# A change to a kernel

A Trainium2 kernel in Tile for eight cores. Each change is traced through the code before it is run; then its result is given, and at the end why.

## The inputs

From the reference program:

~~~python
kernel_name = 'mk_sandwich_d1_jaxref_r4_3aec03'
~~~

The reference program's inputs, by name, type and shape, before any split over the cores:

~~~text
L0_attn_x: bfloat16 [8, 512, 512]
L0_attn_W_DKV: bfloat16 [512, 128]
L0_attn_b_DKV: bfloat16 [128]
L0_attn_W_DQ: bfloat16 [512, 128]
L0_attn_b_DQ: bfloat16 [128]
L0_attn_W_UK: bfloat16 [128, 512]
L0_attn_b_UK: bfloat16 [512]
L0_attn_W_UV: bfloat16 [128, 512]
L0_attn_b_UV: bfloat16 [512]
L0_attn_W_UQ: bfloat16 [128, 512]
L0_attn_b_UQ: bfloat16 [512]
L0_attn_W_KR: bfloat16 [512, 32]
L0_attn_b_KR: bfloat16 [32]
L0_attn_W_QR: bfloat16 [512, 32]
L0_attn_b_QR: bfloat16 [32]
L0_attn_W_O: bfloat16 [512, 512]
L0_attn_b_O: bfloat16 [512]
L0_ffn_router_weight: bfloat16 [16, 512]
L0_ffn_e_bias: bfloat16 [16]
L0_ffn_w_up: bfloat16 [16, 512, 256]
L0_ffn_w_down: bfloat16 [16, 256, 512]
L0_ffn_shared_up: bfloat16 [512, 1024]
L0_ffn_shared_down: bfloat16 [1024, 512]
~~~

## The kernel

This version passes the check below.

~~~python
import math
import numpy as np
import concourse.bass as bass
from concourse import mybir
F32 = mybir.dt.float32
BF16 = mybir.dt.bfloat16
F16 = mybir.dt.float16
I32 = mybir.dt.int32
U32 = mybir.dt.uint32
ACT = mybir.ActivationFunctionType
ALU = mybir.AluOpType
AX = mybir.AxisListType
MESH = ("core_a", "core_b", "hbm")
def input_shard_spec():
    return {"L0_attn_x": (MESH, None, None)}
def _rope_table():
    pos = np.arange(512, dtype=np.float32)[:, None]
    div = np.exp(np.arange(0, 32, 2, dtype=np.float32) * np.float32(-math.log(10000.0) / 32))
    pe = np.zeros((512, 32), dtype=np.float32)
    pe[:, 0::2] = np.sin(pos * div)
    pe[:, 1::2] = np.cos(pos * div)
    return pe
def kernel(tc, ins, outs):
    nc = tc.nc
    out = outs[0]
    g = {k[3:]: v for k, v in ins.items()}
    x = g["attn_x"]
    import ml_dtypes
    ident_np = np.eye(128, dtype=np.float32)
    identf_d = nc.inline_tensor(ident_np, name="identf")
    identb_d = nc.inline_tensor(ident_np.astype(ml_dtypes.bfloat16), name="identb")
    pe_np = np.tile(_rope_table().T, (4, 1)).astype(np.float32)
    pe_np[32:96] = 0.0
    pe_d = nc.inline_tensor(pe_np, name="pet")
    i16 = np.arange(16, dtype=np.float32)
    consts = np.concatenate([i16[:4], i16, 32 * i16 + 1, 480 - 32 * i16, np.ones(16)])
    iot_d = nc.inline_tensor(np.tile(consts[None], (128, 1)).astype(np.float32), name="iotas")
    slot_d = nc.inline_tensor(np.tile(np.arange(1, 1025)[None], (128, 1)).astype(np.float16), name="slots")
    tri_d = nc.inline_tensor(np.triu(np.ones((128, 128)), 1).astype(ml_dtypes.bfloat16), name="tri")
    from contextlib import ExitStack
    es = ExitStack()
    with es:
        W = es.enter_context(tc.sbuf_pool(name="W", bufs=1))
        S = es.enter_context(tc.sbuf_pool(name="S", bufs=1))
        R = es.enter_context(tc.sbuf_pool(name="R", bufs=2))
        R1 = es.enter_context(tc.sbuf_pool(name="R1", bufs=1))
        PS = es.enter_context(tc.psum_pool(name="PS", bufs=2))
        PA = es.enter_context(tc.psum_pool(name="PA", bufs=4))
        xs = ExitStack()
        X = xs.enter_context(tc.sbuf_pool(name="X", bufs=1))
        ats = ExitStack()
        A = ats.enter_context(tc.sbuf_pool(name="A", bufs=1))
        Q = ats.enter_context(tc.sbuf_pool(name="Q", bufs=3))
        def big(dt=F32):
            return PS.tile([128, 1024], dt, name="big")
        def acc(dt=F32):
            return PA.tile([128, 512], dt, name="acc")
        nc.scalar.preload_act_table_set("natural_log_exp_and_others")
        xt = X.tile([128, 4, 512], BF16, name="xt")
        xv = x[:, :, :].rearrange("b (t p) d -> p (b t) d", p=128)
        identb = W.tile([128, 128], BF16, name="identb_s")
        nc.gpsimd.dma_start(out=identb[:], in_=identb_d[:, :])
        for t in range(4):
            (nc.sync, nc.scalar)[t % 2].dma_start(out=xt[:, t, :], in_=xv[:, t, :])
        def wload(name, kt, n, eng, pool=None):
            t = (pool or W).tile([128, kt, n], BF16, name="w_" + name)
            eng.dma_start(out=t[:], in_=g[name][:, :].rearrange("(k p) n -> p k n", p=128))
            return t
        wkr0 = wload("attn_W_KR", 4, 32, nc.sync, A)
        wqr0 = wload("attn_W_QR", 4, 32, nc.sync, A)
        wdkv = wload("attn_W_DKV", 4, 128, nc.scalar, A)
        wdq = wload("attn_W_DQ", 4, 128, nc.sync, A)
        NB = 24
        bias_rows = A.tile([NB, 128], BF16, name="bias_rows")
        nc.vector.memset(bias_rows[:], 0.0)
        for r0, nm in ((20, "attn_b_DKV"), (21, "attn_b_DQ")):
            nc.gpsimd.dma_start(out=bias_rows[r0:r0 + 1, :], in_=g[nm][:].unsqueeze(0))
        for r0, nm in ((22, "attn_b_KR"), (23, "attn_b_QR")):
            nc.gpsimd.dma_start(
                out=bias_rows[r0:r0 + 1, :].rearrange("o (j c) -> o j c", c=32),
                in_=g[nm][:].unsqueeze(0).unsqueeze(0).broadcast_to([1, 4, 32]),
            )
        for r0, nm in ((0, "attn_b_UK"), (8, "attn_b_UQ")):
            nc.gpsimd.dma_start(out=bias_rows[r0:r0 + 8, 32:96], in_=g[nm][:].rearrange("(r c) -> r c", c=64))
        nc.gpsimd.dma_start(out=bias_rows[16:20, :], in_=g["attn_b_UV"][:].rearrange("(r c) -> r c", c=128))
        wukp = A.tile([128, 8, 128], BF16, name="wukp")
        wuqp = A.tile([128, 8, 128], BF16, name="wuqp")
        for w_, nm in ((wukp, "attn_W_UK"), (wuqp, "attn_W_UQ")):
            nc.gpsimd.memset(w_[:], 0.0)
            w0 = wload(nm, 1, 512, nc.scalar, A)
            nc.gpsimd.tensor_copy(w_[:, :, 32:96], w0[:, 0, :].rearrange("p (i c) -> p i c", c=64))
        pet = A.tile([128, 512], F32, name="pet_s")
        nc.sync.dma_start(out=pet[:], in_=pe_d[:, :])
        wuv = wload("attn_W_UV", 1, 512, nc.sync, A)
        wo = wload("attn_W_O", 4, 512, nc.sync, X)
        bo = X.tile([1, 512], BF16, name="bo")
        nc.gpsimd.dma_start(out=bo[:], in_=g["attn_b_O"][:].unsqueeze(0))
        rw = A.tile([16, 512], BF16, name="rw")
        nc.gpsimd.dma_start(out=rw[:], in_=g["ffn_router_weight"][:, :])
        eb = W.tile([128, 16], BF16, name="eb")
        nc.gpsimd.dma_start(out=eb[:], in_=g["ffn_e_bias"][:].unsqueeze(0).broadcast_to([128, 16]))
        iot = W.tile([128, 68], F32, name="iot")
        nc.gpsimd.dma_start(out=iot[:], in_=iot_d[:, :])
        slots = W.tile([128, 1024], F16, name="slots")
        nc.gpsimd.dma_start(out=slots[:], in_=slot_d[:, :])
        tri = W.tile([128, 128], BF16, name="tri_s")
        nc.gpsimd.dma_start(out=tri[:], in_=tri_d[:, :])
        identf = W.tile([128, 128], F32, name="identf_s")
        nc.gpsimd.dma_start(out=identf[:], in_=identf_d[:, :])
        wsu = wload("ffn_shared_up", 4, 1024, nc.sync)
        wsd = wload("ffn_shared_down", 8, 512, nc.sync)
        wall = W.tile([128, 16, 2048], BF16, name="wall")
        for e in range(16):
            nc.sync.dma_start(out=wall[:, e, 0:1024].rearrange("p (k i) -> p k i", k=4), in_=g["ffn_w_up"][e, :, :].rearrange("(k p) i -> p k i", p=128))
            nc.sync.dma_start(out=wall[:, e, 1024:2048].rearrange("p (k h) -> p k h", k=2), in_=g["ffn_w_down"][e, :, :].rearrange("(k p) h -> p k h", p=128))
        ones_row = W.tile([1, 128], BF16, name="ones_row")
        nc.vector.memset(ones_row[:], 1.0)
        onesb = W.tile([128, 128], BF16, name="onesb")
        nc.vector.memset(onesb[:], 1.0)
        onesf = W.tile([128, 1], F32, name="onesf")
        nc.vector.memset(onesf[:], 1.0)
        epsT = W.tile([128, 1], F32, name="epsT")
        nc.vector.memset(epsT[:], 1e-5)
        wkr = A.tile([128, 4, 4, 32], BF16, name="wkr")
        wqr = A.tile([128, 4, 4, 32], BF16, name="wqr")
        nc.vector.tensor_copy(wkr[:], wkr0[:].unsqueeze(2).broadcast_to([128, 4, 4, 32]))
        nc.vector.tensor_copy(wqr[:], wqr0[:].unsqueeze(2).broadcast_to([128, 4, 4, 32]))
        def ln_coef(mv, n, tag):
            rs = R.tile([128, n], F32, name="rs" + tag)
            nc.scalar.activation(rs[:], mv[:, :, 1], ACT.Ln, bias=epsT[:], scale=1.0)
            nc.scalar.activation(rs[:], rs[:], ACT.Exp, scale=-0.5)
            nm = R.tile([128, n], F32, name="nm" + tag)
            nc.vector.scalar_tensor_tensor(nm[:], mv[:, :, 0], -1.0, rs[:], ALU.mult, ALU.mult)
            return rs, nm
        def stats(mv, i, src, tag):
            st = R.tile([128, 6], F32, name="st" + tag)
            nc.vector.bn_stats(st[:], src)
            nc.vector.bn_aggr(mv[:, i, :], st[:])
        xnT = A.tile([128, 4, 512], BF16, name="xnT")
        for t in range(4):
            mv = R.tile([128, 1, 2], F32, name="mva")
            stats(mv, 0, xt[:, t, :], "a")
            rs, nm = ln_coef(mv, 1, "a")
            xn = Q.tile([128, 512], BF16, name="xn")
            nc.vector.tensor_scalar(xn[:], xt[:, t, :], rs[:], nm[:], ALU.mult, ALU.add)
            pt = acc(BF16)
            for k in range(4):
                nc.tensor.transpose(pt[:, 128 * k:128 * k + 128], xn[:, 128 * k:128 * k + 128], identb[:])
            nc.scalar.copy(xnT[:, :, 128 * t:128 * t + 128], pt[:].rearrange("p (k c) -> p k c", k=4))
        pb = acc()
        nc.tensor.matmul(pb[:, 0:NB], lhsT=bias_rows[:], rhs=identb[0:NB, 0:NB], start=True, stop=True)
        bcol = W.tile([128, NB], F32, name="bcol")
        nc.vector.tensor_copy(bcol[:], pb[:, 0:NB])
        kr = A.tile([128, 512], BF16, name="kr")
        qr = A.tile([128, 512], BF16, name="qr")
        kS = A.tile([128, 8, 512], BF16, name="kS")
        qS = A.tile([128, 8, 512], BF16, name="qS")
        for w, dst, bi in ((wkr, kr, 22), (wqr, qr, 23)):
            p = acc()
            for k in range(4):
                nc.tensor.matmul(p[:], lhsT=w[:, k].rearrange("p j c -> p (j c)"), rhs=xnT[:, k, :], start=(k == 0), stop=(k == 3))
            nc.vector.scalar_tensor_tensor(dst[:], p[:], bcol[:, bi:bi + 1], pet[:], ALU.add, ALU.mult)
        ckv = A.tile([128, 512], BF16, name="ckv")
        cq = A.tile([128, 512], BF16, name="cq")
        for w, dst, bi in ((wdkv, ckv, 20), (wdq, cq, 21)):
            p = acc()
            for k in range(4):
                nc.tensor.matmul(p[:], lhsT=w[:, k, :], rhs=xnT[:, k, :], start=(k == 0), stop=(k == 3))
            nc.scalar.activation(dst[:], p[:], ACT.Identity, bias=bcol[:, bi:bi + 1])
        def kq(pi):
            for w, src, dst, b0, rp in ((wukp, ckv, kS, 0, kr), (wuqp, cq, qS, 8, qr)):
                p = acc()
                nc.tensor.matmul(p[:], lhsT=w[:, pi, :], rhs=src[:], start=True, stop=True)
                nc.vector.scalar_tensor_tensor(dst[:, pi, :], p[:], bcol[:, b0 + pi:b0 + pi + 1], rp[:], ALU.add, ALU.add)
        vA = [A.tile([128, 16, 33], BF16, name=f"v{i}") for i in range(4)]
        def vproj(kt):
            p = acc()
            nc.tensor.matmul(p[:], lhsT=ckv[:, 128 * kt:128 * kt + 128], rhs=wuv[:, 0, :], start=True, stop=True)
            nc.vector.tensor_copy(vA[kt][:, :, 0:32], p[:].rearrange("p (h c) -> p h c", c=32))
            nc.vector.memset(vA[kt][:, :, 32:33], 1.0)
        isq = 1.0 / math.sqrt(32.0)
        ctxT = [X.tile([128, 512], BF16, name=f"ctx{i}") for i in range(4)]
        rall = S.tile([128, 64], F32, name="rall")
        def finish_ctx(av, hg, half):
            a3 = av[:, 0:264].rearrange("p (q c) -> p q c", c=33)
            rc = rall[:, 32 * half + 8 * hg:32 * half + 8 * hg + 8]
            nc.vector.reciprocal(rc, a3[:, :, 32])
            cn = Q.tile([128, 2, 128], BF16, name="cn")
            nc.vector.tensor_tensor(
                cn[:].rearrange("p q (h c) -> p (q h) c", c=32), a3[:, :, 0:32],
                rc.unsqueeze(2).broadcast_to([128, 8, 32]), ALU.mult)
            yield
            pt = acc(BF16)
            for q in range(2):
                nc.tensor.transpose(pt[:, 128 * q:128 * q + 128], cn[:, q, :], identb[:])
            nc.vector.tensor_scalar(ctxT[hg][:, 256 * half:256 * half + 256], pt[:, 0:256], bcol[:, 16 + hg:17 + hg], None, ALU.add)
        def scores(i):
            half, pi, kp = i // 16, (i % 16) // 2, i % 2
            sc = big()
            for kk in range(2):
                kt = 2 * kp + kk
                for j in range(2):
                    nc.tensor.matmul(
                        sc[:, 512 * j + 256 * kk:512 * j + 256 * kk + 256],
                        lhsT=kS[64 * j:64 * j + 64, pi, 128 * kt:128 * kt + 128],
                        rhs=qS[64 * j:64 * j + 64, pi, 256 * half:256 * half + 256],
                        start=True, stop=True, tile_position=(64 * j, 0))
            P = Q.tile([128, 1024], BF16, name="P")
            nc.scalar.activation(P[:], sc[:], ACT.Exp, scale=isq)
            return P
        def values(i, P, av):
            pi, kp = (i % 16) // 2, i % 2
            hg, pr_ = pi // 2, pi % 2
            for kk in range(2):
                kt = 2 * kp + kk
                for j in range(2):
                    hl = 2 * pr_ + j
                    for q in range(2):
                        c0 = 33 * (4 * q + hl)
                        b0 = 512 * j + 256 * kk + 128 * q
                        nc.tensor.matmul(
                            av[:, c0:c0 + 33], lhsT=P[:, b0:b0 + 128], rhs=vA[kt][:, 4 * hg + hl, :],
                            start=(pr_ == 0 and kt == 0 and j == 0 and q == 0),
                            stop=(pr_ == 1 and kt == 3 and j == 1 and q == 1))
        def attn_max(hg, half):
            av = acc()
            for hl in range(4):
                pi, j = 2 * hg + hl // 2, hl % 2
                for q in range(2):
                    t = 2 * half + q
                    sc = acc()
                    nc.tensor.matmul(sc[:], lhsT=qS[64 * j:64 * j + 64, pi, 128 * t:128 * t + 128],
                                     rhs=kS[64 * j:64 * j + 64, pi, :], start=True, stop=True, tile_position=(64 * j, 0))
                    nb = Q.tile([128, 1], F32, name="nb")
                    nc.vector.tensor_reduce(nb[:], sc[:], AX.X, ALU.max)
                    nc.vector.tensor_scalar(nb[:], nb[:], -isq, None, ALU.mult)
                    P = Q.tile([128, 1024], BF16, name="P")
                    nc.scalar.activation(P[:, 0:512], sc[:], ACT.Exp, scale=isq, bias=nb[:])
                    pt = acc(BF16)
                    for kt in range(4):
                        nc.tensor.transpose(pt[:, 128 * kt:128 * kt + 128], P[:, 128 * kt:128 * kt + 128], identb[:])
                    PT = Q.tile([128, 512], BF16, name="xn")
                    nc.vector.tensor_copy(PT[:], pt[:])
                    c0 = 33 * (4 * q + hl)
                    for kt in range(4):
                        nc.tensor.matmul(av[:, c0:c0 + 33], lhsT=PT[:, 128 * kt:128 * kt + 128], rhs=vA[kt][:, 4 * hg + hl, :],
                                         start=(hl == 0 and q == 0 and kt == 0), stop=(hl == 3 and q == 1 and kt == 3))
            for _ in finish_ctx(av, hg, half):
                pass
        zr = S.tile([128, 4, 512], F32, name="zr")
        nmz = S.tile([128, 4], F32, name="nmz")
        xnTb = S.tile([128, 4, 512], BF16, name="xnTb")
        xn2b = S.tile([128, 4, 512], BF16, name="xn2b")
        D = [None, None]
        s8 = [S.tile([128, 2, 8], F32, name=f"s8{i}") for i in range(2)]
        w12 = [S.tile([128, 2, 2], F32, name=f"w12{i}") for i in range(2)]
        ems = [S.tile([128, 2, 16], F32, name=f"em{i}") for i in range(2)]
        ens = [S.tile([128, 2, 16], F32, name=f"en{i}") for i in range(2)]
        cwrs = [S.tile([128, 2, 16], F32, name=f"cwr{i}") for i in range(2)]
        ecs = [S.tile([1, 16], I32, name=f"ecs{i}") for i in range(2)]
        rwT = W.tile([128, 4, 16], BF16, name="rwT")
        def router_weights():
            pr = acc()
            for k in range(4):
                nc.tensor.matmul(pr[:, 16 * k:16 * k + 16], lhsT=rw[:, 128 * k:128 * k + 128], rhs=identb[0:16, 0:16], start=True, stop=True)
            nc.vector.tensor_copy(rwT[:].rearrange("p k e -> p (k e)"), pr[:, 0:64])
        los_of = {}
        def post_attn(half):
            t0 = 2 * half
            late = half == 1
            mv = R.tile([128, 2, 2], F32, name="mvb")
            ps = []
            for i in range(2):
                t = t0 + i
                p = acc()
                for k in range(4):
                    nc.tensor.matmul(p[:], lhsT=ctxT[k][:, 128 * t:128 * t + 128], rhs=wo[:, k, :], start=(k == 0), stop=False)
                    if k == 1 and not late:
                        yield
                nc.tensor.matmul(p[:], lhsT=ones_row[:], rhs=bo[:], start=False, stop=True)
                if not late:
                    stats(mv, i, p[:], "b")
                ps.append(p)
                yield
            if late:
                for i in range(2):
                    stats(mv, i, ps[i][:], "b")
            rs, nm = ln_coef(mv, 2, "b")
            nc.vector.tensor_copy(nmz[:, t0:t0 + 2], nm[:])
            yield
            if not late:
                yield
            mv = R.tile([128, 2, 2], F32, name="mvc")
            for i in range(2):
                t = t0 + i
                nc.vector.scalar_tensor_tensor(zr[:, t, :], ps[i][:], rs[:, i:i + 1], xt[:, t, :], ALU.mult, ALU.add)
                if i == 0 and not late:
                    yield
            for i in range(2):
                stats(mv, i, zr[:, t0 + i, :], "c")
            yield
            rs, nm = ln_coef(mv, 2, "c")
            yield
            if not late:
                yield
            los = []
            xns = []
            for i in range(2):
                t = t0 + i
                if late:
                    nc.scalar.activation(xn2b[:, t, :], zr[:, t, :], ACT.Identity, scale=rs[:, i:i + 1], bias=nm[:, i:i + 1])
                xn2 = R.tile([128, 512], F32, name="xn2")
                nc.vector.tensor_scalar(xn2[:], zr[:, t, :], rs[:, i:i + 1], nm[:, i:i + 1], ALU.mult, ALU.add)
                xns.append(xn2)
                if not late:
                    nc.gpsimd.tensor_copy(xn2b[:, t, :], xn2[:])
            if not late:
                yield
            for i in range(2):
                t = t0 + i
                xn2 = xns[i]
                lo = R.tile([128, 512], BF16, name="lo")
                nc.vector.tensor_tensor(lo[:], xn2[:], xn2b[:, t, :], ALU.subtract)
                los.append(lo)
            los_of[half] = los
        def logits(half):
            t0 = 2 * half
            late = half == 1
            los = los_of[half]
            xloT = R1.tile([128, 4, 256], BF16, name="xloT")
            for part in range(2):
                pts = []
                for i in range(2):
                    t = t0 + i
                    src = los[i][:] if part else xn2b[:, t, :]
                    pt = acc(BF16)
                    pts.append(pt)
                    for k in range(4):
                        nc.tensor.transpose(pt[:, 128 * k:128 * k + 128], src[:, 128 * k:128 * k + 128], identb[:])
                for i, pt in enumerate(pts):
                    t = t0 + i
                    dst = xloT[:, :, 128 * i:128 * i + 128] if part else xnTb[:, :, 128 * t:128 * t + 128]
                    pv = pt[:].rearrange("p (k c) -> p k c", k=4)
                    nc.scalar.copy(dst, pv)
                yield
            pl = acc()
            for i in range(2):
                for part in range(2):
                    for k in range(4):
                        src = xloT[:, k, 128 * i:128 * i + 128] if part else xnTb[:, k, 128 * (t0 + i):128 * (t0 + i) + 128]
                        nc.tensor.matmul(pl[:, 16 * i:16 * i + 16], lhsT=src, rhs=rwT[:, k, :],
                                         start=(i == 0 and part == 0 and k == 0), stop=(i == 1 and part == 1 and k == 3))
            yield
            en = ens[half]
            nc.scalar.activation(en[:].rearrange("p i e -> p (i e)"), pl[:, 0:32], ACT.Exp, scale=-1.0)
        def route(half):
            en = ens[half]
            sg = R.tile([128, 2, 16], F32, name="sg")
            nc.vector.tensor_scalar(en[:], en[:], 1.0, None, ALU.add)
            nc.vector.reciprocal(sg[:], en[:])
            sb = R.tile([128, 8, 4], F32, name="sb")
            nc.vector.tensor_tensor(sb[:].rearrange("p (i g) e -> p i (g e)", i=2), sg[:], eb[:].unsqueeze(1).broadcast_to([128, 2, 16]), ALU.add)
            yield
            s6 = R.tile([128, 8, 6], F32, name="s6")
            nc.vector.tensor_tensor(s6[:, :, 0:3], sb[:, :, 0:3], sb[:, :, 1:4], ALU.add)
            nc.vector.tensor_tensor(s6[:, :, 3:5], sb[:, :, 0:2], sb[:, :, 2:4], ALU.add)
            nc.vector.tensor_tensor(s6[:, :, 5:6], sb[:, :, 0:1], sb[:, :, 3:4], ALU.add)
            gs = R.tile([128, 2, 8], F32, name="gs")
            nc.vector.memset(gs[:, :, 4:8], -1e30)
            nc.vector.tensor_reduce(gs[:, :, 0:4], s6[:].rearrange("p (i g) c -> p i g c", i=2), AX.X, ALU.max)
            gi = R.tile([128, 2, 8], U32, name="gi")
            ei = R.tile([128, 2, 8], U32, name="ei")
            gx = R.tile([128, 2, 8], F32, name="gx")
            gm = R.tile([128, 2, 4], F32, name="gm")
            g2 = R.tile([128, 2, 4], F32, name="g2")
            ms = R.tile([128, 2, 16], F32, name="ms")
            em = ems[half]
            e2 = R.tile([128, 2, 16], F32, name="e2")
            def top2(vals, idx, io, n, hot, hot2):
                for i in range(2):
                    nc.vector.max(gx[:, i, :], vals[:, i, :])
                    nc.vector.max_index(idx[:, i, :], gx[:, i, :], vals[:, i, :])
                idf = R.tile([128, 2, 2], F32, name="idf")
                nc.vector.tensor_copy(idf[:], idx[:, :, 0:2])
                iob = io.unsqueeze(1).broadcast_to([128, 2, n])
                nc.vector.tensor_tensor(hot[:], iob, idf[:, :, 0:1].broadcast_to([128, 2, n]), ALU.is_equal)
                nc.vector.tensor_tensor(hot2[:], iob, idf[:, :, 1:2].broadcast_to([128, 2, n]), ALU.is_equal)
                nc.vector.tensor_tensor(hot[:], hot[:], hot2[:], ALU.add)
            yield
            top2(gs, gi, iot[:, 0:4], 4, gm, g2)
            nc.vector.tensor_tensor(ms[:].rearrange("p i (g e) -> p (i g) e", e=4), sb[:],
                                    gm[:].rearrange("p i g -> p (i g)").unsqueeze(2).broadcast_to([128, 8, 4]), ALU.mult)
            top2(ms, ei, iot[:, 4:20], 16, em, e2)
            yield
            wg = R.tile([128, 2, 16], F32, name="wg")
            nc.vector.tensor_tensor(wg[:], em[:], sg[:], ALU.mult)
            ws = R.tile([128, 2], F32, name="ws")
            nc.vector.tensor_reduce(ws[:], wg[:], AX.X, ALU.add)
            nc.vector.tensor_scalar(ws[:], ws[:], 1e-20, None, ALU.add)
            nc.vector.reciprocal(ws[:], ws[:])
            cwr = cwrs[half]
            nc.vector.tensor_tensor(cwr[:], wg[:], ws[:].unsqueeze(2).broadcast_to([128, 2, 16]), ALU.mult)
            nc.vector.tensor_scalar(cwr[:], cwr[:], 1e-18, None, ALU.max)
            nc.scalar.activation(cwr[:], cwr[:], ACT.Ln)
            nc.scalar.activation(cwr[:], cwr[:], ACT.Exp, scale=0.5)
            yield
            emb = R.tile([128, 2, 16], BF16, name="emb")
            nc.vector.tensor_copy(emb[:], em[:])
            pd = acc()
            nc.tensor.matmul(pd[:, 32:48], lhsT=onesb[:], rhs=emb[:, 0, :], start=True, stop=False)
            nc.tensor.matmul(pd[:, 32:48], lhsT=onesb[:], rhs=emb[:, 1, :], start=False, stop=False)
            nc.tensor.matmul(pd[:, 0:16], lhsT=tri[:], rhs=emb[:, 0, :], start=False, stop=False)
            nc.tensor.matmul(pd[:, 16:32], lhsT=tri[:], rhs=emb[:, 1, :], start=False, stop=False)
            nc.tensor.matmul(pd[:, 16:32], lhsT=onesb[:], rhs=emb[:, 0, :], start=False, stop=True)
            pos = R.tile([128, 2, 16], F32, name="pos")
            nc.vector.tensor_copy(pos[:].rearrange("p i e -> p (i e)"), pd[:, 0:32])
            nn = R.tile([128, 16], F32, name="nn")
            nc.vector.tensor_scalar(nn[:], pd[:, 32:48], 1.0 / 32, -0.515625, ALU.mult, ALU.add)
            nc.vector.tensor_scalar(nn[:], nn[:], 12582912.0, None, ALU.add)
            nc.vector.tensor_scalar(nn[:], nn[:], 12582912.0, 0.0, ALU.subtract, ALU.max)
            oc = R.tile([128, 16], F32, name="oc")
            nc.vector.tensor_tensor_scan(oc[:], iot[:, 52:68], nn[:], 0.0, ALU.mult, ALU.add)
            yield
            dl = R.tile([128, 16], F32, name="dl")
            nc.vector.tensor_tensor(dl[:], oc[:], nn[:], ALU.subtract)
            nc.vector.scalar_tensor_tensor(dl[:], dl[:], 32.0, iot[:, 36:52], ALU.mult, ALU.add)
            gp = R.tile([128, 2, 16], F32, name="gp")
            nc.vector.scalar_tensor_tensor(gp[:], pos[:], 31.5, dl[:].unsqueeze(1).broadcast_to([128, 2, 16]), ALU.is_ge, ALU.mult)
            sm = R.tile([128, 2, 16], F32, name="sm")
            nc.vector.tensor_tensor(sm[:], pos[:], iot[:, 20:36].unsqueeze(1).broadcast_to([128, 2, 16]), ALU.add)
            nc.vector.tensor_tensor(sm[:], sm[:], gp[:], ALU.add)
            nc.vector.tensor_tensor(sm[:], sm[:], em[:], ALU.mult)
            s8h, w12h = s8[half], w12[half]
            for i in range(2):
                nc.vector.max(s8h[:, i, :], sm[:, i, :])
            le = R1.tile([1, 16, 16], F32, name="le")
            nc.vector.tensor_tensor(le[:], oc[0:1, :].unsqueeze(1).broadcast_to([1, 16, 16]),
                                    iot[0:1, 4:20].unsqueeze(2).broadcast_to([1, 16, 16]), ALU.is_le)
            ef = R.tile([1, 16], F32, name="ef")
            nc.vector.tensor_reduce(ef[:], le[:], AX.X, ALU.add)
            nc.vector.tensor_scalar(ecs[half][:], ef[:], 15.0, None, ALU.min)
            yield
            yield
            wq = R.tile([128, 16], F32, name="wq")
            for i in range(2):
                for j in range(2):
                    nc.vector.scalar_tensor_tensor(wq[:], sm[:, i, :], s8h[:, i, j:j + 1], cwr[:, i, :], ALU.is_equal, ALU.mult, accum_out=w12h[:, i, j:j + 1])
            D[half] = R1.tile([128, 2, 1024], BF16, name="D")
            for i in range(2):
                D2 = R1.tile([128, 1024], BF16, name="D2")
                nc.vector.tensor_scalar(D[half][:, i, :], slots[:], s8h[:, i, 0:1], w12h[:, i, 0:1], ALU.is_equal, ALU.mult)
                nc.vector.tensor_scalar(D2[:], slots[:], s8h[:, i, 1:2], w12h[:, i, 1:2], ALU.is_equal, ALU.mult)
                nc.vector.tensor_tensor(D[half][:, i, :], D[half][:, i, :], D2[:], ALU.add)
        def loop():
            kq(0)
            kq(1)
            vproj(0)
            fillers = []
            Ps = {0: scores(0), 1: scores(1)}
            for i in range(32):
                half, pi, kp = i // 16, (i % 16) // 2, i % 2
                if pi % 2 == 0 and kp == 0:
                    av = acc()
                if i == 0:
                    for kt in range(1, 4):
                        vproj(kt)
                    router_weights()
                values(i, Ps.pop(i), av)
                if i + 2 < 32:
                    Ps[i + 2] = scores(i + 2)
                if half == 0 and kp == 0 and pi + 2 < 8:
                    kq(pi + 2)
                for f in list(fillers):
                    if next(f, 0) is not None and f in fillers:
                        fillers.remove(f)
                if pi % 2 == 1 and kp == 1:
                    f = finish_ctx(av, pi // 2, half)
                    next(f)
                    fillers.insert(0, f)
                    if pi == 7 and half == 0:
                        in_range(0)
                        fillers.append(post_attn(0))
                yield
            for f in fillers:
                for _ in f:
                    pass
        def in_range(half):
            okr = R.tile([128, 32], F32, name="okr")
            rh = rall[:, 32 * half:32 * half + 32]
            nc.vector.tensor_scalar(okr[:], rh, 1e-30, None, ALU.is_ge)
            nc.vector.scalar_tensor_tensor(okr[:], rh, 1e20, okr[:], ALU.is_le, ALU.mult, accum_out=okc[:, half:half + 1])
        okc = S.tile([128, 2], F32, name="okc")
        for f in loop():
            pass
        in_range(1)
        pf = acc()
        nc.tensor.matmul(pf[0:1, 0:1], lhsT=okc[:, 0:1], rhs=onesf[:, 0:1], start=True, stop=False)
        nc.tensor.matmul(pf[0:1, 0:1], lhsT=okc[:, 1:2], rhs=onesf[:, 0:1], start=False, stop=True)
        flag = S.tile([1, 1], I32, name="flag")
        nc.vector.tensor_scalar(flag[:], pf[0:1, 0:1], 8191.5, None, ALU.is_lt)
        rv = nc.values_load(flag[:], min_val=0, max_val=1)
        with tc.If(rv != 0, preferred_fallthrough_block=False):
            for half in range(2):
                for hg in range(4):
                    attn_max(hg, half)
            for _ in post_attn(0):
                pass
        ats.close()
        def drain(*gens):
            gens = list(gens)
            while gens:
                for f in list(gens):
                    if next(f, 0) is not None:
                        gens.remove(f)
        gB = post_attn(1)
        next(gB)
        next(gB)
        lg = logits(0)
        drain(lg)
        with tc.high_priority():
            drain(route(0))
        drain(gB)
        xs.close()
        M = es.enter_context(tc.sbuf_pool(name="M", bufs=1))
        M2 = es.enter_context(tc.sbuf_pool(name="M2", bufs=2))
        NR = 15
        RG = es.enter_context(tc.sbuf_pool(name="RG", bufs=NR))
        ring = {}
        queue = []
        def pump(limit):
            while queue and len(ring) < limit:
                half, c = queue.pop(0)
                ev = nc.sync.value_load(ecs[half][0:1, c:c + 1], min_val=0, max_val=15)
                r = RG.tile([128, 2048], BF16, name="ring")
                nc.sync.dma_start(out=r[:], in_=wall[:, bass.ds(ev, 1), :].rearrange("p o f -> p (o f)"))
                ring[half, c] = r
        def wchunk(half, ch):
            return wall[:, ch, :] if ch < 16 else ring[half, ch - 16][:]
        def shared_up(half, ash):
            for m in range(4):
                p = acc()
                for mm in range(2):
                    for k in range(4):
                        c0 = 128 * (2 * m + mm)
                        nc.tensor.matmul(p[:, 256 * mm:256 * mm + 256], lhsT=wsu[:, k, c0:c0 + 128],
                                         rhs=xnTb[:, k, 256 * half:256 * half + 256], start=(k == 0), stop=(k == 3))
                r = M2.tile([128, 512], BF16, name="r")
                nc.scalar.activation(r[:], p[:], ACT.Relu)
                nc.scalar.activation(ash[:, 2 * m:2 * m + 2, :].rearrange("p m n -> p (m n)"), r[:], ACT.Square)
                yield
        def shared_down(ash, accum):
            for i in range(2):
                for m in range(8):
                    nc.tensor.matmul(accum[:, 512 * i:512 * i + 512], lhsT=ash[:, m, 128 * i:128 * i + 128], rhs=wsd[:, m, :], start=(m == 0), stop=False)
                yield
        def moe(half, accum):
            DwT = M.tile([128, 8, 256], BF16, name="DwT")
            xgs = {}
            def dispatch(sh):
                xg = xgs[sh] = M2.tile([128, 4, 512], BF16, name="xg")
                for k in range(4):
                    p = acc()
                    for i in range(2):
                        nc.tensor.matmul(p[:], lhsT=xn2b[:, 2 * half + i, 128 * k:128 * k + 128], rhs=D[half][:, i, 512 * sh:512 * sh + 512], start=(i == 0), stop=(i == 1))
                    if k < 3:
                        nc.scalar.copy(xg[:, k, :], p[:])
                    else:
                        nc.vector.tensor_copy(xg[:, k, :], p[:])
            dispatch(0)
            yield
            dispatch(1)
            yield
            for sp in range(4):
                pt = acc(BF16)
                for st in range(2):
                    for i in range(2):
                        s0 = 256 * sp + 128 * st
                        nc.tensor.transpose(pt[:, 256 * st + 128 * i:256 * st + 128 * i + 128], D[half][:, i, s0:s0 + 128], identb[:])
                nc.vector.tensor_scalar(DwT[:, 2 * sp:2 * sp + 2, :].rearrange("p s n -> p (s n)"), pt[:], 0.0, None, ALU.is_gt)
                if sp % 2:
                    yield
            for sp in (0, 1, 2, 3):
                    sh, s2 = sp // 2, sp % 2
                    xg = xgs[sh]
                    ncol = 8 if sp < 3 else 7
                    pu = acc()
                    for cc in range(ncol):
                        w = wchunk(half, 8 * sp + cc)
                        for m in range(2):
                            for k in range(4):
                                nc.tensor.matmul(pu[:, 256 * m + 32 * cc:256 * m + 32 * cc + 32],
                                                 lhsT=w[:, 256 * k + 128 * m:256 * k + 128 * m + 128],
                                                 rhs=xg[:, k, 256 * s2 + 32 * cc:256 * s2 + 32 * cc + 32],
                                                 start=(k == 0), stop=(k == 3))
                    r = M2.tile([128, 2, 256], BF16, name="r2")
                    a = M2.tile([128, 2, 256], BF16, name="r2a")
                    nw = 32 * ncol
                    nc.scalar.activation(r[:, :, 0:nw], pu[:].rearrange("p (m n) -> p m n", m=2)[:, :, 0:nw], ACT.Relu)
                    nc.vector.tensor_tensor(a[:, :, 0:nw], r[:, :, 0:nw], r[:, :, 0:nw], ALU.mult)
                    yield
                    for st in range(2):
                        n4 = min(4, ncol - 4 * st)
                        py = acc()
                        for kk in range(2):
                            for c4 in range(n4):
                                w = wchunk(half, 8 * sp + 4 * st + c4)
                                nc.tensor.matmul(py[32 * c4:32 * c4 + 32, :], lhsT=a[:, kk, 128 * st + 32 * c4:128 * st + 32 * c4 + 32],
                                                 rhs=w[:, 1024 + 512 * kk:1536 + 512 * kk], start=(kk == 0), stop=(kk == 1), tile_position=(0, 32 * c4))
                        for c4 in range(n4):
                            ring.pop((half, 8 * sp + 4 * st + c4 - 16), None)
                        pump(NR - 4)
                        y = M2.tile([128, 512], BF16, name="y")
                        if st:
                            nc.scalar.copy(y[0:32 * n4, :], py[0:32 * n4, :])
                        else:
                            nc.vector.tensor_copy(y[0:32 * n4, :], py[0:32 * n4, :])
                        yield
                        last = sp == 3 and st == 1
                        for i in range(2):
                            nc.tensor.matmul(accum[:, 512 * i:512 * i + 512], lhsT=DwT[0:32 * n4, 2 * sp + st, 128 * i:128 * i + 128], rhs=y[0:32 * n4, :], start=False, stop=last)
        ov = out[:, :, :].rearrange("r (t p) d -> t p r d", p=128)
        def final(half, accum):
            t0 = 2 * half
            for i in range(2):
                t = t0 + i
                mv = R.tile([128, 1, 2], F32, name="mvd")
                p = accum[:, 512 * i:512 * i + 512]
                stats(mv, 0, p, "d")
                rs, nm = ln_coef(mv, 1, "d")
                nc.vector.tensor_tensor(nm[:], nm[:], nmz[:, t:t + 1], ALU.add)
                tmp = R.tile([128, 512], F32, name="xn2")
                nc.scalar.activation(tmp[:], p, ACT.Identity, bias=nm[:], scale=rs[:])
                yo = M2.tile([128, 512], BF16, name="yo")
                nc.vector.tensor_tensor(yo[:], tmp[:], zr[:, t, :], ALU.add)
                for c in range(2):
                    every = RG.tile([128, 2048], BF16, name="ring")
                    ev = every[:].rearrange("p (r f) -> p r f", r=8)
                    with tc.collective(replica_groups=[list(range(8))], shared_outs=[ev], sems=1) as cc:
                        (recv,) = cc.sems
                        inc = cc.remote_dma_broadcast_einops(ev, yo[:, 256 * c:256 * c + 256], remote_sem=recv, repeat="R p f -> S p R f")
                        cc.wait_inc(recv, inc, acquire=[ev])
                    nc.sync.dma_start(out=ov[t][:, :, 256 * c:256 * c + 256], in_=ev)
        def chain(*gens):
            for f in gens:
                yield from f
        queue += [(0, c) for c in range(15)]
        pump(NR)
        ash = M.tile([128, 8, 256], BF16, name="ash")
        accA = big()
        drain(shared_up(0, ash))
        drain(shared_down(ash, accA))
        def second():
            yield from logits(1)
            r1 = route(1)
            while True:
                with tc.high_priority():
                    if next(r1, 0) is not None:
                        return
                yield
        drain(second(), moe(0, accA))
        queue += [(1, c) for c in range(15)]
        pump(NR - 4)
        ash = M.tile([128, 8, 256], BF16, name="ash")
        accB = big()
        drain(shared_up(1, ash))
        drain(shared_down(ash, accB))
        final(0, accA)
        drain(moe(1, accB))
        final(1, accB)
~~~

## The check

Each version is built for the chip and then run in the instruction-level simulator with its race detector on. The run must end, and the outputs must be finite and agree with the reference within bounds. A version can fail by a data race, a semaphore race, a deadlock, NaN or inf, wrong values, a read of memory that it has not written, or a refusal by the build. The simulator fills memory that was never written with NaN and refuses most reads of bytes that still belong to an earlier tile. Tile gives a tile its slot at its first write; tiles of one tag take their slots in the order in which the code first writes them, while other ready work may be reordered; a deadlock over slots is found when the kernel is built.

## Change 1, to the kernel above

~~~diff
--- before.py
+++ after.py
@@ -46,6 +46,14 @@
         R1 = es.enter_context(tc.sbuf_pool(name="R1", bufs=1))
         PS = es.enter_context(tc.psum_pool(name="PS", bufs=2))
         PA = es.enter_context(tc.psum_pool(name="PA", bufs=4))
+        E1 = es.enter_context(tc.sbuf_pool(name="E1", bufs=1))
+        E2 = es.enter_context(tc.sbuf_pool(name="E2", bufs=2))
+        def drain(*gens):
+            gens = list(gens)
+            while gens:
+                for f in list(gens):
+                    if next(f, 0) is not None:
+                        gens.remove(f)
         xs = ExitStack()
         X = xs.enter_context(tc.sbuf_pool(name="X", bufs=1))
         ats = ExitStack()
@@ -445,7 +453,8 @@
             for i in range(2):
                 for j in range(2):
                     nc.vector.scalar_tensor_tensor(wq[:], sm[:, i, :], s8h[:, i, j:j + 1], cwr[:, i, :], ALU.is_equal, ALU.mult, accum_out=w12h[:, i, j:j + 1])
-            D[half] = R1.tile([128, 2, 1024], BF16, name="D")
+            if half == 1:
+                D[1] = R1.tile([128, 2, 1024], BF16, name="D")
             for i in range(2):
                 D2 = R1.tile([128, 1024], BF16, name="D2")
                 nc.vector.tensor_scalar(D[half][:, i, :], slots[:], s8h[:, i, 0:1], w12h[:, i, 0:1], ALU.is_equal, ALU.mult)
@@ -498,28 +507,42 @@
         nc.tensor.matmul(pf[0:1, 0:1], lhsT=okc[:, 1:2], rhs=onesf[:, 0:1], start=False, stop=True)
         flag = S.tile([1, 1], I32, name="flag")
         nc.vector.tensor_scalar(flag[:], pf[0:1, 0:1], 8191.5, None, ALU.is_lt)
+        D[0] = R1.tile([128, 2, 1024], BF16, name="D")
+        drain(logits(0))
+        drain(route(0))
         rv = nc.values_load(flag[:], min_val=0, max_val=1)
         with tc.If(rv != 0, preferred_fallthrough_block=False):
             for half in range(2):
                 for hg in range(4):
                     attn_max(hg, half)
-            for _ in post_attn(0):
-                pass
+            drain(post_attn(0))
+            drain(logits(0))
+            drain(route(0))
         ats.close()
-        def drain(*gens):
-            gens = list(gens)
-            while gens:
-                for f in list(gens):
-                    if next(f, 0) is not None:
-                        gens.remove(f)
+        def shared_up(half, ash):
+            for m in range(4):
+                p = acc()
+                for mm in range(2):
+                    for k in range(4):
+                        c0 = 128 * (2 * m + mm)
+                        nc.tensor.matmul(p[:, 256 * mm:256 * mm + 256], lhsT=wsu[:, k, c0:c0 + 128],
+                                         rhs=xnTb[:, k, 256 * half:256 * half + 256], start=(k == 0), stop=(k == 3))
+                r = E2.tile([128, 512], BF16, name="r")
+                nc.scalar.activation(r[:], p[:], ACT.Relu)
+                nc.scalar.activation(ash[:, 2 * m:2 * m + 2, :].rearrange("p m n -> p (m n)"), r[:], ACT.Square)
+                yield
+        def shared_down(ash, accum):
+            for i in range(2):
+                for m in range(8):
+                    nc.tensor.matmul(accum[:, 512 * i:512 * i + 512], lhsT=ash[:, m, 128 * i:128 * i + 128], rhs=wsd[:, m, :], start=(m == 0), stop=False)
+                yield
         gB = post_attn(1)
         next(gB)
         next(gB)
-        lg = logits(0)
-        drain(lg)
-        with tc.high_priority():
-            drain(route(0))
-        drain(gB)
+        ash = E1.tile([128, 8, 256], BF16, name="ash")
+        accA = big()
+        drain(gB, shared_up(0, ash))
+        drain(shared_down(ash, accA))
         xs.close()
         M = es.enter_context(tc.sbuf_pool(name="M", bufs=1))
         M2 = es.enter_context(tc.sbuf_pool(name="M2", bufs=2))
@@ -536,23 +559,6 @@
                 ring[half, c] = r
         def wchunk(half, ch):
             return wall[:, ch, :] if ch < 16 else ring[half, ch - 16][:]
-        def shared_up(half, ash):
-            for m in range(4):
-                p = acc()
-                for mm in range(2):
-                    for k in range(4):
-                        c0 = 128 * (2 * m + mm)
-                        nc.tensor.matmul(p[:, 256 * mm:256 * mm + 256], lhsT=wsu[:, k, c0:c0 + 128],
-                                         rhs=xnTb[:, k, 256 * half:256 * half + 256], start=(k == 0), stop=(k == 3))
-                r = M2.tile([128, 512], BF16, name="r")
-                nc.scalar.activation(r[:], p[:], ACT.Relu)
-                nc.scalar.activation(ash[:, 2 * m:2 * m + 2, :].rearrange("p m n -> p (m n)"), r[:], ACT.Square)
-                yield
-        def shared_down(ash, accum):
-            for i in range(2):
-                for m in range(8):
-                    nc.tensor.matmul(accum[:, 512 * i:512 * i + 512], lhsT=ash[:, m, 128 * i:128 * i + 128], rhs=wsd[:, m, :], start=(m == 0), stop=False)
-                yield
         def moe(half, accum):
             DwT = M.tile([128, 8, 256], BF16, name="DwT")
             xgs = {}
@@ -621,6 +627,7 @@
         ov = out[:, :, :].rearrange("r (t p) d -> t p r d", p=128)
         def final(half, accum):
             t0 = 2 * half
+            evs = [RG.tile([128, 2048], BF16, name="ring") for _ in range(4)]
             for i in range(2):
                 t = t0 + i
                 mv = R.tile([128, 1, 2], F32, name="mvd")
@@ -633,8 +640,7 @@
                 yo = M2.tile([128, 512], BF16, name="yo")
                 nc.vector.tensor_tensor(yo[:], tmp[:], zr[:, t, :], ALU.add)
                 for c in range(2):
-                    every = RG.tile([128, 2048], BF16, name="ring")
-                    ev = every[:].rearrange("p (r f) -> p r f", r=8)
+                    ev = evs[2 * i + c][:].rearrange("p (r f) -> p r f", r=8)
                     with tc.collective(replica_groups=[list(range(8))], shared_outs=[ev], sems=1) as cc:
                         (recv,) = cc.sems
                         inc = cc.remote_dma_broadcast_einops(ev, yo[:, 256 * c:256 * c + 256], remote_sem=recv, repeat="R p f -> S p R f")
@@ -645,10 +651,6 @@
                 yield from f
         queue += [(0, c) for c in range(15)]
         pump(NR)
-        ash = M.tile([128, 8, 256], BF16, name="ash")
-        accA = big()
-        drain(shared_up(0, ash))
-        drain(shared_down(ash, accA))
         def second():
             yield from logits(1)
             r1 = route(1)
@@ -660,10 +662,11 @@
         drain(second(), moe(0, accA))
         queue += [(1, c) for c in range(15)]
         pump(NR - 4)
-        ash = M.tile([128, 8, 256], BF16, name="ash")
+        ash = E1.tile([128, 8, 256], BF16, name="ash")
         accB = big()
         drain(shared_up(1, ash))
         drain(shared_down(ash, accB))
         final(0, accA)
+        pump(NR)
         drain(moe(1, accB))
         final(1, accB)
~~~

### Trace

1. Hunks in diff order.
 - Pools `E1` (bufs 1) and `E2` (bufs 2) open before `X`, and `drain` moves up.
 - `route` creates `D` only for half 1.
 - `D[0]` is created before the `If`. `logits(0)` and `route(0)` run before the `If`, and again inside it after `attn_max` and `post_attn(0)`.
 - `shared_up`/`shared_down` move up, and tag `r` goes from `M2` to `E2`.
 - `ash` and `accA` are created before `xs.close()`, with `drain(gB, shared_up(0, ash))`.
 - The old `shared_up` text, and the later `ash`/`accA` block, are removed.
 - `final` makes four `ring` tiles at its head.
 - The second `ash` comes from `E1`, and `pump(NR)` is added after `final(0, accA)`.

2. Space. `E1` is 8·256·2 = 4096 bytes and `E2` is 2·1024 = 2048, so 6144 in all. They now live during attention too, so that phase is totalled with 32-byte rounding.
 - `W`: 65536 (`wall`) + 16384 (`wsu`, `wsd`) + 2048 (`slots`) + 2144 of small tiles = 86112.
 - `S`: 8192 (`zr`) + 8192 (`xnTb`, `xn2b`) + 1440 = 17824.
 - `R`: about 5696 per set, twice, 11392.
 - `R1`: 2048 + 1024 + 4096 + 2048 = 9216.
 - `X`: 4096 + 4096 + 1024 + 4096 = 13312.
 - `A`: about 43904, of which `kS`/`qS` are 16384.
 - `Q`: 3·(1024 + 512 + 2048 + 32) = 10848.
 With 6144 the sum is 198752. The Trainium skill's SBUF page gives about 208 KiB usable. It fits by about 14 KiB.

3. The later phase: 86112 + 17824 + 11392 + 9216 + 6144 = 130688. `M` holds `DwT`, 4096. `M2` holds `xg` 4096, `r2` 1024, `r2a` 1024, `y` 1024, `yo` 1024, twice: 16384. `RG` is 15·4096 = 61440. The total is 212608, which leaves only about 200 bytes. Is that more than before? The old `M` carried `ash` (4096) and the old `M2` carried `r` (2·1024); exactly those 6144 bytes moved to `E1`/`E2`, and no other tag grew. The peak is unchanged to the byte. The pools still nest: `E1`/`E2` are entered before `xs`, so closing `ats` and then `xs` frees from the top.

4. Names. `drain` is first called after `in_range(1)` and is defined near the top. `shared_up` uses `acc`, `wsu`, `xnTb`, `E2`, all defined earlier. `drain` removes a generator when `next(f, 0)` returns 0, so bare yields keep it. `pump` still precedes its first call.

5. Does `logits(0)` before the `If` read written data? It reads `los_of[0]` and `xn2b[:, 0:2]`, from `post_attn(0)`. That generator is appended to `fillers` at i = 15, and `for f in fillers: for _ in f: pass` exhausts it at the end of `loop`. `rwT` was written at i = 0 by `router_weights()`. All are written.

6. Does `D[0]` have its first write outside the `If`? `D[0] = R1.tile(...)` is written by `nc.vector.tensor_scalar(D[half][:, i, :], slots[:], ...)` in the first `drain(route(0))`, before `values_load`. With `if half == 1:` the conditional run rewrites the same tile object, so a skipped branch leaves valid data. The same holds for `xnTb`, `ens[0]`, `cwrs[0]`, `s8[0]`, `w12[0]` and `ecs[0]`, all `S` tiles.

7. Is any tile first written in the `If` read after it? `post_attn(0)` in the branch makes new `lo` tiles and rebinds `los_of[0]`; the only later readers of `los_of[0]` are in the `logits(0)` of the same branch. After the branch `logits(1)` reads `los_of[1]`. No tile escapes the branch.

8. Is a rerun idempotent? `route` changes `en` in place (`en + 1`), so a second run on old `en` would be wrong. The branch runs `logits(0)` first, whose last activation rewrites `en` from `pl`. `s8h`, `w12h`, `cwr`, `ecs` are likewise overwritten, and `D` starts from a plain write. Closed.

9. Tag `D` has one slot. `D[1]` is written by `route(1)` while `moe(0)` is interleaved. In `drain(second(), moe(0, accA))`, `logits(1)` yields three times and `route` seven times before it writes `D`, so the write falls around the eleventh round. `moe(0)` reads `D[0]` in `dispatch(0)`, `dispatch(1)` and the four transposes, done by its fourth round. The readers come first in the code, and the release of `D[0]` does not need `D[1]`. No cycle.

10. PSUM slots. After two `next(gB)` calls, two `acc` banks hold `ps[0]` and `ps[1]`. Before that all earlier `acc` tiles have their last reader in the code (`pf` is read by the `flag` write). `shared_up` takes one `acc` per m: m = 0 and m = 1 take the other two, m = 2 needs one released. Its reader is the `Relu` activation of the m = 0 tile, which depends on nothing in `gB`. `gB` itself asks for no further `acc`. No cycle over four slots.

11. `accA = big()`. The `scores` tiles are all consumed by the end of `loop`, and `attn_max` uses `acc` only. `accA` occupies two banks, one per `512 * i`. `shared_down` starts each bank with `start=(m == 0)`, and each start clears a different 2 KiB bank, as the Trainium skill's PSUM page describes the zero region. Nothing else writes these banks until `moe(0)` adds with `start=False`. `accB` takes the second slot.

12. `shared_up` packs two groups into one bank. The mm = 0 group finishes its k = 3 before mm = 1 starts; the clear removes bits, not data, per the same page. The reader comes after both.

13. Is `ash` safe with one slot? The second `ash` is first written by `shared_up(1, ash)`, after the last `lhsT=ash` read of the first `shared_down`. The tile wait covers it.

14. Ring counts. `moe(0)` pops c = 0..7 at sp = 2 and 8..14 at sp = 3, so `ring` is empty. `pump(NR - 4)` loads (1,0)..(1,10), 11 tiles. `final(0)` creates four `evs`, written in the order `2 * i + c` = 0, 1, 2, 3: 11 + 4 = 15 slots. `pump(NR)` then sees `len(ring)` = 11 and loads (1,11)..(1,14).

15. Do those four loads deadlock? Each needs a slot. An `ev` slot frees when its store on `nc.sync` has read it, which needs `cc.wait_inc(recv, inc, acquire=[ev])`, and so the eight sends of `yo`. The sends need `accA`, `zr` and `nmz`, all complete before `moe(1)`. Neither the sends nor the stores need (1,11). The loads follow the `ev` writes in tag order, and a blocked load that takes an `ev` slot is issued on SP only after the store that frees it. No cycle, across cores either, since all run the same order.

16. Can a peer still write an `ev` slot when (1,11) lands there? The load waits for the store, the store for the receive wait. The inside of `tc.collective` is left out; the tile, shape and wait calls it gets are the former ones. In `final(1)` all ring tiles are popped and their matmul readers precede it, so four slots become free. `moe(1)`'s own `pump(NR - 4)` finds an empty queue.

17. `wchunk(1, ch)` for ch 27..30 reads `ring[1, 11..14]`. Before the change the inner `pump` filled them; now `pump(NR)` does, before `moe(1)` is traced. Every key exists.

18. Removing `tc.high_priority()` around `route(0)` changes only priority; Tile tracks the dependences. `E2`, `E1` operands go to ScalarE and TensorE, legal.

19. Forecast. No fault was found. The riskiest new accesses are the four ring loads that reuse `ev` slots, closed by the store after `cc.wait_inc(recv, inc, acquire=[ev])`, and the reuse of state across the `If`, closed by `D[0] = R1.tile(...)` ahead of the first `drain(route(0))`. The remaining doubt is the larger body of the `If` and the spare bytes, about 200, which did not change. A pass is expected.

Verdict before the run: it passes the check (chance of passing: 82 in 100).

### Result

The version passed the check.

## Why change 1 passed

A near version read memory that it had not written, or went out of bounds:

~~~text
concourse.bass_interp.WorkerFailure: Worker process crashed during simulation: 1 (exit code 1), 2 (exit code 1), 3 (exit code 1), 4 (exit code 1), 5 (exit code 1), 6 (exit code 1), 7 (exit code 1), 8 (exit code 1)
Worker 1 raised RuntimeError: Attempt to read data for sbuf tensor D_2580 (id: 417) accessed memory that's potentially conflicting with
- D_1163 (line 456, id: 174)
(The other workers' errors are in this exception's `raised`, and on stderr.)
~~~

From that version to this one:

~~~diff
--- before.py
+++ after.py
@@ -454,5 +454,6 @@
                 for j in range(2):
                     nc.vector.scalar_tensor_tensor(wq[:], sm[:, i, :], s8h[:, i, j:j + 1], cwr[:, i, :], ALU.is_equal, ALU.mult, accum_out=w12h[:, i, j:j + 1])
-            D[half] = R1.tile([128, 2, 1024], BF16, name="D")
+            if half == 1:
+                D[1] = R1.tile([128, 2, 1024], BF16, name="D")
             for i in range(2):
                 D2 = R1.tile([128, 1024], BF16, name="D2")
@@ -507,4 +508,5 @@
         flag = S.tile([1, 1], I32, name="flag")
         nc.vector.tensor_scalar(flag[:], pf[0:1, 0:1], 8191.5, None, ALU.is_lt)
+        D[0] = R1.tile([128, 2, 1024], BF16, name="D")
         drain(logits(0))
         drain(route(0))
~~~

The riskiest spot is `D` in pool `R1` (bufs=1, so one slot for that tag). `route(0)` is now traced twice: before the `If`, and again inside it after `attn_max`. The later reader is `moe(0)`, through `rhs=D[half][:, i, 512 * sh:512 * sh + 512]` and the transposes of `D[half]`.

What keeps it right is `D[0] = R1.tile([128, 2, 1024], BF16, name="D")` ahead of `drain(logits(0))`, with `if half == 1:` guarding the allocation in `route`. Both traces of `route(0)` then write one tile object, so `moe(0)` reads valid bytes whether the branch runs or is skipped.

The near version kept `D[half] = R1.tile(...)` in `route`. Tracing the branch rebound `D[0]` in Python to a second tile, first written only inside the `If`. Its run reported a read of `D_2580` conflicting with `D_1163`: two tiles of tag `D` on one slot. Likely the branch was skipped, so the slot still belonged to the first tile when `moe(0)` read the second; the message names the tiles but not the reading instruction. The rule comes from the message and the stated check: most reads of bytes that still belong to an earlier tile are refused. One removed line and three added lines are the whole difference between the versions.

On a chip. No chip run of this version is shown, and a pass in the simulator leaves that open.

The trace in hindsight. Step 6 decided it: both runs of `route(0)` write "the same tile object", so "a skipped branch leaves valid data". Step 7 checked that no tile first written in the branch is read after it.

Step 9's count, "`route` seven times before it writes `D`", holds on a recount. The yields before `D` are one after `sb`, one after `g2`/`top2` is defined, one after the second `top2` call, one after the `cwr` activations, one after `oc`, and two after `ecs`: seven; with three from `logits(1)` the write falls in the eleventh round, as written. Its "four transposes" are sixteen, into four `pt` tiles; they are still all traced by the fourth round of `moe(0)`.

Step 5 is false about where `post_attn(0)` ends. With `late` false it has eleven yields and is advanced once per iteration from i = 16, so it ends at i = 27 and is removed from `fillers` before the closing `for f in fillers` loop. Its conclusion stands, because `xn2b` and `los_of[0]` are written before `logits(0)` either way.

Step 16 rested on the left-out inside of `tc.collective`. The pass settles the doubt about space for the check. It shows that the larger `If` builds.

To carry over. When a helper that allocates a tile is traced again inside a conditional arm, check whether a later reader uses the tile object bound in that arm; one allocated before the `If` and rewritten in the arm stays valid on both paths.
